# A change to a kernel

A Trainium2 kernel in raw Bass. Each change is traced through the code before it is run; then its result is given, and at the end why.

## The inputs

From the reference program:

~~~python
kernel_name = 'mk_hybrid_d2_jaxref_r8_6a40ac'
~~~

The reference program's inputs, by name, type and shape:

~~~text
L0_attn_a_x: float32 [1, 2048, 128]
L0_attn_a_W_r: float32 [128, 128]
L0_attn_a_W_k: float32 [128, 128]
L0_attn_a_W_v: float32 [128, 128]
L0_attn_a_W_w: float32 [128, 128]
L0_attn_a_W_o: float32 [128, 128]
L0_attn_a_u: float32 [16, 8]
L0_attn_a_tm_r: float32 [128]
L0_attn_a_tm_k: float32 [128]
L0_attn_a_tm_v: float32 [128]
L0_attn_a_tm_w: float32 [128]
L0_attn_a_ln_w: float32 [8]
L0_attn_a_ln_b: float32 [8]
L0_attn_b_W_qkv: float32 [384, 128]
L0_attn_b_W_out: float32 [128, 128]
L0_ffn_Wg: float32 [128, 8]
L0_ffn_bg: float32 [8]
L0_ffn_W1: float32 [8, 128, 256]
L0_ffn_b1: float32 [8, 256]
L0_ffn_W2: float32 [8, 256, 128]
L0_ffn_b2: float32 [8, 128]
L1_attn_a_W_q: float32 [128, 128]
L1_attn_a_W_k: float32 [128, 128]
L1_attn_a_W_v: float32 [128, 128]
L1_attn_a_b_q: float32 [128]
L1_attn_a_b_k: float32 [128]
L1_attn_a_b_v: float32 [128]
L1_attn_b_wq: float32 [128, 1024]
L1_attn_b_wk_down: float32 [128, 64]
L1_attn_b_wv_down: float32 [128, 64]
L1_attn_b_wk_up: float32 [32, 128]
L1_attn_b_wv_up: float32 [32, 128]
L1_attn_b_wo: float32 [1024, 128]
L1_ffn_W1: float32 [128, 512]
L1_ffn_b1: float32 [512]
L1_ffn_W2: float32 [512, 128]
L1_ffn_b2: float32 [128]
L1_ffn_ln_gamma: float32 [128]
L1_ffn_ln_beta: float32 [128]
L1_ffn_Wr: float32 [128, 8]
L1_ffn_br: float32 [8]
~~~

## The kernel

This version passes the check below. Parts that the changes do not touch are left out, as marked.

~~~python
from contextlib import ExitStack
import numpy as np
import concourse.bass as bass
from concourse import mybir
F32 = mybir.dt.float32
BF16 = mybir.dt.bfloat16
I32 = mybir.dt.int32
ALU = mybir.AluOpType
ACT = mybir.ActivationFunctionType
AX = mybir.AxisListType
RADD = bass.bass_isa.ReduceOp.add
P = 128
T = 2048
NT = T // P
CH = 512
NC = T // CH
TPC = CH // P
MASKED = -1.0e30
LOWEST = -3.0e38
# ... lines 20 to 45 left out
class Kernel:
# ... lines 47 to 49 left out
        sb = self.sb
        self.X = sb("X", [P, NT, P])
# ... lines 52 to 60 left out
        self.den_rope = self.cst[:, 3 * P:4 * P]
        self.den_latent = self.cst[:, 4 * P:5 * P]
        self.mask_qk = sb("mask_qk", [P, P], BF16)
        self.mask_kq = sb("mask_kq", [P, P], BF16)
        self.identb = sb("identb", [P, P], BF16)
        self.onesb = sb("onesb", [P, P], BF16)
        self.eps = sb("eps", [P, 1])
        self.PS = ctx.enter_context(nc.psum_tensor("PS", [P, 8, CH], F32))
    def sb(self, name, shape, dt=F32, ctx=None):
        return (ctx or self.ctx).enter_context(self.nc.sbuf_tensor("sb_" + name, shape, dt))
# ... lines 71 to 73 left out
    def bank(self, b, cols=CH):
        return self.PS[:, b, 0:cols]
N_CST = 5 + 8 + 2
class NormMemory:
    def __init__(self, k):
# ... lines 79 to 82 left out
        self.uses = 0
# ... lines 84 to 88 left out
        self.steps = k.sem("ln_steps")
# ... lines 90 to 97 left out
class RouterMemory:
    def __init__(self, k):
# ... lines 100 to 102 left out
        self.exps = k.sem("router_exps")
        self.steps = k.sem("router_steps")
        self.uses = self.step_count = 0
# ... lines 106 to 109 left out
class LayerNorm(Stage):
    def __init__(self, k, src, dst, dst_t, src_ready, gamma=None, beta=None, banks=(0, 1, 2, 3)):
        self.k, self.src, self.dst, self.dst_t = k, src, dst, dst_t
# ... lines 113 to 122 left out
    def vector(self, v):
        m, first = self.mem, self.use * (NT + 1)
        for c in range(NC):
            for sem, val in self.src_ready(c):
                v.wait_ge(sem, val)
            for n in range(c * TPC, (c + 1) * TPC):
                v.bn_stats(m.stats[:, n, :], self.src[:, n, :]).then_inc(m.steps, 1)
        for n in range(NT):
            v.wait_ge(m.steps, first + n + 1)
# ... lines 132 to 134 left out
        v.reciprocal(m.rstd[:, :], m.sd[:, :]).then_inc(m.steps, 1)
        v.wait_ge(m.steps, first + NT + 1)
# ... lines 137 to 148 left out
    def scalar(self, s):
# ... lines 150 to 152 left out
        for c in range(NC):
            s.wait_ge(m.turned, self.chunk_ready(c))
            out = self.dst_t[:, 1 + c * CH:1 + (c + 1) * CH]
            if self.gamma is None:
                s.activation(out, self.k.bank(self.banks[c]), ACT.Copy).then_inc(m.ready, 1)
# ... lines 158 to 160 left out
class Setup:
    def __init__(self, k):
        self.k = k
        sb = k.sb
# ... lines 165 to 169 left out
        self.steps = k.sem("setup_steps")
# ... lines 171 to 188 left out
        k.wqkvT = sb("wqkvT", [P, 5, P])
        k.woutT = sb("woutT", [P, 4, P])
# ... lines 191 to 197 left out
        sb = lambda n, sh, dt=F32: self.k.sb(n, sh, dt, ctx)
        self.k.wT = sb("wT", [P, 5, P])
        self.k.wvrep = sb("wvrep", [P, 8, P])
        self.rows = sb("rows", [32, P])
# ... lines 202 to 254 left out
    def sync(self, sp):
        sp.dma_start(self.k.X[:, :, :], self.k.d["L0_attn_a_x"][0].rearrange("(n p) d -> p n d", p=P)) \
            .then_inc(self.loaded_x, 16)
        for dst, src in self.loads():
            sp.dma_start(dst, src).then_inc(self.loaded, 16)
# ... lines 260 to 273 left out
    def tensor(self, pe):
        k = self.k
        pe.wait_ge(self.loaded, self.n_loaded)
        pe.wait_ge(self.steps, 1)
        n = 0
        for ins_, _ in self.groups():
# ... lines 280 to 287 left out
        ins = pe.transpose(k.PS[:, n % 2, 64:96], self.rows[:, :], k.cst[0:32, 0:32])
# ... lines 289 to 304 left out
        k, ch = self.k, Chain(v, self.steps)
# ... lines 306 to 312 left out
        for _, out in self.groups():
# ... lines 314 to 346 left out
def split_rows(ch, v, full, rest, part, out, k):
    for r in range(3):
        src = full if r == 0 else rest
# ... lines 350 to 356 left out
class Perturb:
    def __init__(self, k):
        self.k = k
        sb = k.sb
        self.steps = k.sem("perturb_steps")
# ... lines 362 to 380 left out
    def gpsimd(self, g):
        k = self.k
        ch = Chain(g, self.steps)
# ... lines 384 to 391 left out
        for out, src in ((self.a[:, 0, :], k.w1[:, 0, :]), (self.a[:, 1, :], w2), (self.ab[:, :], k.b1[:, 0, :]),
                         (self.ac[:, :], k.b1col[:, 0:1])):
# ... lines 394 to 397 left out
        g.sem_clear(self.steps)
        with g.Fori(0, 31):
# ... lines 400 to 422 left out
            g.sem_clear(self.steps)
        ch = Chain(g, self.steps)
        th = self.found[:, :].bitcast(F32)
        for i, (a, src, out) in enumerate(((self.a[:, 0, :], k.w1[:, 0, :], k.w1[:, 1, :]),
                                           (self.a[:, 1, :], w2, k.w1b[:, 1, :, :].rearrange("p m d -> p (m d)")),
                                           (self.ab[:, :], k.b1[:, 0, :], k.b1[:, 1, :]),
                                           (self.ac[:, :], k.b1col[:, 0:1], k.b1col[:, 1:2]))):
# ... lines 430 to 447 left out
        ch = Chain(v, self.rows_split)
# ... lines 449 to 455 left out
class Rwkv(Stage):
# ... lines 457 to 480 left out
        self.steps = s("steps")
        self.zeroed = s("zeroed")
    def alloc(self, ctx):
        sb = lambda n, sh: self.k.sb("rw_" + n, sh, ctx=ctx)
# ... lines 485 to 497 left out
    def vector(self, v):
# ... lines 499 to 502 left out
        def turn(c):
# ... lines 504 to 508 left out
            before = self.ht[:, bass.ds(c * CH, CH)]
# ... lines 510 to 527 left out
            v.tensor_tensor(self.o[:, :], self.o[:, :], k.bank(6), ALU.add).then_inc(self.o_sb, 1)
            v.wait_ge(self.mean, c + 1)
            v.tensor_tensor(self.oc[:, :], self.o[:, :], k.bank(1), ALU.subtract).then_inc(self.centred, 1)
# ... lines 531 to 541 left out
    def scalar(self, s):
        k = self.k
        s.wait_ge(k.setup.ready, 1)
        def turn(c):
            s.wait_ge(self.gated, c)
            for i, (out, f, kw) in enumerate(((self.r, ACT.Sigmoid, {}), (self.kk, ACT.Copy, {}),
                                              (self.v, ACT.Copy, {}), (self.w, ACT.Sigmoid, {}))):
                s.wait_ge(self.projected, c * 4 + i + 1)
                s.activation(out[:, :], k.bank(i), f, **kw).then_inc(self.taken, 1)
            s.activation(self.ek[:, :], k.bank(1), ACT.Exp, bias=k.vec[:, 4:5]).then_inc(self.taken, 1)
            for j in range(8):
# ... lines 553 to 555 left out
                s.activation(self.vj[:, b, :], k.bank(4 + b), ACT.Copy).then_inc(self.vrep_used[b], 1)
# ... lines 557 to 559 left out
            s.activation(self.sd[:, :], k.bank(2), ACT.Sqrt, bias=k.eps[:, :]).then_inc(self.dev, 1)
        each(s, NC, turn)
    def gpsimd(self, g):
        def turn(c):
            for j in range(8):
# ... lines 565 to 567 left out
                g.wait_ge(self.steps, c * self.STEPS + (3 + j - 1 if j >= 2 else 0))
                g.tensor_tensor(self.kvj[:, b, :], self.kk[:, :], self.vj[:, b, :], ALU.mult).then_inc(self.kv[b], 1)
        each(g, NC, turn)
    def tensor(self, pe):
        k = self.k
        pe.wait_ge(self.ln.ready, self.ln.all_ready)
        def turn(c):
# ... lines 575 to 579 left out
            def values(j):
# ... lines 581 to 588 left out
            pe.matmul(k.bank(0), k.group_sum, self.rk[:, :], start=True, stop=True).then_inc(self.bonus, 1)
# ... lines 590 to 597 left out
            pe.matmul(k.bank(1), k.group_mean, self.o[:, :], start=True, stop=True).then_inc(self.mean, 1)
            pe.wait_ge(self.squared, c + 1)
            pe.matmul(k.bank(2), k.group_mean, self.sq[:, :], start=True, stop=True).then_inc(self.var, 1)
# ... lines 601 to 606 left out
class Experts(Stage):
# ... lines 608 to 620 left out
    def tensor(self, pe):
        k, E, M = self.k, self.E, self.M
        uses = E * M // 4
        for sem, val in [*self.router.banks_free(), *self.needs]:
            pe.wait_ge(sem, val)
        def turn(c):
            x = self.ht[:, bass.ds(1 + c * CH, CH)]
            def hidden(e):
                for m in range(M):
                    b, n = (e * M + m) % 4, (e * M + m) // 4
                    pe.wait_ge(self.hid_used[b], self.hid0 + c * uses + n)
                    pe.matmul(k.bank(b), self.w1(e, m), x, start=True, stop=True).then_inc(self.hid[b], 1)
            def output(e):
# ... lines 634 to 638 left out
                for m in range(M):
                    q, n = (e * M + m) % 4, (e * M + m) // 4
                    pe.wait_ge(self.hid_used[q], self.hid0 + c * uses + n + 1)
# ... lines 642 to 652 left out
    def scalar(self, s):
        k, E, M = self.k, self.E, self.M
        uses = E * M // 4
        for sem, val in self.needs:
            s.wait_ge(sem, val)
        def turn(c):
            for e in range(E):
                s.wait_ge(self.out[e % 2], self.out0 + c * (E // 2) + e // 2)
                for m in range(M):
                    b, n = (e * M + m) % 4, (e * M + m) // 4
                    s.wait_ge(self.hid[b], self.hid0 + c * uses + n + 1)
                    s.activation(self.g[:, e % 2, m, :], k.bank(b), self.func, bias=self.b1(e, m)) \
                        .then_inc(self.hid_used[b], 1)
        each(s, NC, turn)
    def vector(self, v):
        k, E = self.k, self.E
        def turn(c):
            for e in range(E):
# ... lines 671 to 674 left out
                for i in range(TPC):
                    xi = k.X[:, bass.ds(c * TPC + i, 1), :]
# ... lines 677 to 682 left out
        each(v, NC, turn)
    def x_ready(self, c):
        return [(self.ready, self.ready0 + c + 1)]
class Router(Stage):
    def __init__(self, k, name, ht, ln, w, bias, top2):
        self.k, self.ht, self.ln, self.w, self.bias, self.top2 = k, ht, ln, w, bias, top2
        m = k.router_mem
        self.logits, self.shifted, self.exps, self.steps, self.read = m.logits, m.shifted, m.exps, m.steps, m.read
        self.nth, self.step0 = m.uses + 1, m.step_count
        m.uses += 1
# ... lines 693 to 700 left out
    def scalar(self, s):
        m = self.k.router_mem
        s.wait_ge(self.shifted, self.nth)
        s.activation(m.p[:, :, :], m.p[:, :, :], ACT.Exp, scale=0.2 if self.top2 else 1.0).then_inc(self.exps, 1)
    def banks_free(self):
        return [(self.read, self.nth)]
    def vector(self, v):
        k, m, ch = self.k, self.k.router_mem, Chain(v, self.steps, self.step0)
# ... lines 709 to 715 left out
        ch(v.tensor_reduce(m.a[:, :, :], m.p[:, :, :], AX.X, ALU.max))
        v.tensor_tensor(m.p[:, :, :], m.p[:, :, :], col(m.a[:, :, :]), ALU.subtract).then_inc(self.shifted, 1)
        v.wait_ge(self.exps, self.nth)
        ch(v.tensor_reduce(m.a[:, :, :], m.p[:, :, :], AX.X, ALU.add))
        ch(v.reciprocal(m.a[:, :, :], m.a[:, :, :]))
        ch(v.tensor_tensor(m.p[:, :, :], m.p[:, :, :], col(m.a[:, :, :]), ALU.mult))
        if not self.top2:
            ch(v.tensor_copy(k.gates[:, :, 0:1], m.p[:, :, 0:1]))
            ch(v.tensor_reduce(k.gates[:, :, 1:2], m.p[:, :, 1:8], AX.X, ALU.add))
# ... lines 725 to 728 left out
        for r in range(2):
            sel = m.sel[:, r, :, :]
            ch(v.tensor_reduce(m.a[:, :, :], m.left[:, :, :], AX.X, ALU.max))
            ch(v.tensor_tensor(sel, m.left[:, :, :], col(m.a[:, :, :]), ALU.is_equal))
            ch(v.tensor_tensor(sel, sel, order, ALU.mult))
            ch(v.tensor_reduce(m.a[:, :, :], sel, AX.X, ALU.max))
            ch(v.tensor_tensor(sel, sel, col(m.a[:, :, :]), ALU.is_equal))
            if r == 0:
                ch(v.scalar_tensor_tensor(m.left[:, :, :], sel, -2.0, m.left[:, :, :], ALU.mult, ALU.add))
        ch(v.tensor_tensor(m.sel[:, 0, :, :], m.sel[:, 0, :, :], m.sel[:, 1, :, :], ALU.add))
        ch(v.tensor_tensor(m.p[:, :, :], m.p[:, :, :], m.sel[:, 0, :, :], ALU.mult))
        ch(v.tensor_reduce(m.a[:, :, :], m.p[:, :, :], AX.X, ALU.add))
        ch(v.tensor_scalar(m.a[:, :, :], m.a[:, :, :], 1e-9, None, ALU.add))
        ch(v.reciprocal(m.a[:, :, :], m.a[:, :, :]))
# ... lines 743 to 749 stand in the diff
        self.sources, self.blocks, self.rows, self.kheads = sources, blocks, rows, kheads
        self.value_w, self.vheads, self.vdim, self.scale = value_w, vheads, vdim, scale
        self.den, self.wout, self.nb, self.scratch, self.rotate = den, wout, blocks_out, scratch, rotate
        self.NP = 1 + max(b[0] for b in blocks[0])
        s = lambda n: k.sem(name + "_" + n)
        self.filled = s("filled")
        self.table = s("table")
        self.projected = s("projected")
        self.split = s("split")
        self.stored = [s(f"stored{i}") for i in range(len(sources))]
        self.steps = s("steps")
# ... lines 761 to 768 stand in the diff
        self.exps = [s(f"exps{p}") for p in range(2)]
        self.weighted = s("weighted")
        self.moved = s("moved")
        self.normed = s("normed")
        self.ready = s("ready")
        self.units = [(c, kj) for c in range(NC) for kj in range((c + 1) * TPC)]
        self.plan = self.make_plan()
    def alloc(self, ctx):
        sb = lambda n, sh, dt=F32: self.k.sb(self.name + "_" + n, sh, dt, ctx)
# ... lines 778 to 787 stand in the diff
        with ExitStack() as c:
            self.PT = self.k.sb(self.name + "_PT", [P, 2, 4, CH], F32, c)
        with ExitStack() as c:
            self.parts = self.k.sb(self.name + "_parts", [P, 2, 3, CH], BF16, c)
# ... lines 792 to 823 stand in the diff
        q0 = max(0, kj - c * TPC) * P
        return g, c, kj, q0
    def chunk(self, g, c):
        return g * NC + c
    def tensor(self, pe):
        k, ns = self.k, len(self.sources)
        pe.wait_ge(self.ln.ready, self.ln.all_ready)
        def turn(c):
            for i, (w, partner, m) in enumerate(self.sources):
# ... lines 833 to 839 left out
                if partner is not None:
                    ins = pe.matmul(k.PS[0:m, b + 1, :], partner, h, start=True, stop=True)
                ins.then_inc(self.projected, 1)
        each(pe, NC, turn)
        pe.wait_ge(self.filled, 1)
        for c in range(NC):
            pe.wait_ge(self.values, max(0, c - 1))
            for i in range(TPC):
                n = c * TPC + i
# ... lines 849 to 886 stand in the diff
            pe.wait_ge(self.moved, n + 1)
            return pe.matmul(k.bank(bank), self.den, self.O[:, n % 2, blk, :], start=True, stop=True)
        _, g, c = item
        n = self.chunk(g, c)
        pe.wait_ge(self.normed, self.nb * (n + 1))
        for i in range(TPC):
            for blk in range(self.nb):
# ... lines 894 to 921 stand in the diff
        g, c, kj, q0 = self.unit(u)
# ... lines 923 to 933 stand in the diff
            b, p0 = self.o_bank(n, j)
            v = self.V[:, kj, (4 * g + j) if self.vheads > 4 else g, :]
            ins = pe.matmul(k.PS[p0:p0 + self.vdim + 1, b, q0:CH], v, self.PT[:, u % 2, j, q0:CH],
                            start=(kj == 0), stop=(kj == last))
        ins.then_inc(self.weighted, 1)
    def scalar(self, s):
        k, v = self.k, self.vdim
        s.wait_ge(self.filled, 1)
        for c in range(NC):
            s.wait_ge(self.vproj, c + 1)
            s.activation(self.V[:, c * TPC:(c + 1) * TPC, :, 0:v],
                         k.PS[:, 4 + c % 2, :].rearrange("p (n d) -> p n d", n=TPC)[:, :, 0:self.vheads * v]
                         .rearrange("p n (h d) -> p n h d", h=self.vheads), ACT.Copy).then_inc(self.values, 1)
        total = self.NQ * len(self.units)
        for sem in self.stored:
            s.wait_ge(sem, 16 * NC)
        for u in range(total + 1):
            if u < total:
                _, _, _, q0 = self.unit(u)
                if u >= 2:
                    s.wait_ge(self.weighted, u - 1)
                for p in range(2):
                    s.wait_ge(self.scores[p], u + 1)
                    s.activation(self.PT[:, u % 2, 2 * p:2 * p + 2, q0:CH], k.PS[:, 2 * p:2 * p + 2, q0:CH],
                                 ACT.Exp, scale=self.scale).then_inc(self.exps[p], 1)
            if u:
                g, c, kj, _ = self.unit(u - 1)
                if kj == (c + 1) * TPC - 1:
                    n = self.chunk(g, c)
# ... lines 963 to 976 stand in the diff
            ch = Chain(v, self.steps, 3 + c * per)
            if self.rotate:
                v.wait_ge(self.table, 16 * c + 16)
            for i, (w, partner, m) in enumerate(self.sources):
                b = 2 * (i % 2)
                x, y, part = self.x[0:m, :], self.y[0:m, :], self.parts[0:m, i % 2, :, :]
                v.wait_ge(self.projected, c * ns + i + 1)
                if partner is not None:
# ... lines 985 to 993 left out
                ch(v.tensor_copy(part[:, 0, :], x))
                ch(v.tensor_tensor(x, x, part[:, 0, :], ALU.subtract))
                ch(v.tensor_copy(part[:, 1, :], x))
                v.tensor_tensor(part[:, 2, :], x, part[:, 1, :], ALU.subtract).then_inc(self.split, 1)
                v.wait_ge(self.split, c * ns + i + 1)
            assert ch.n == per, ch.n
        each(v, NC, turn)
        ch = Chain(v, self.steps, 3 + NC * per)
        ring = 0
# ... lines 1003 to 1046 stand in the diff
            _, g, c = item
# ... lines 1048 to 1054 stand in the diff
    def stacks(self, g):
        out = []
        qb, kb = self.blocks
        for j in range(4):
            for pas, row, parts, rep, rows in qb:
                out.append(self.stack(self.Q[:, g % 2, j, pas, :], row, parts, rep, rows, *self.q_source(g, j)))
        for j in range(self.kheads):
            for pas, row, parts, rep, rows in kb:
                out.append(self.stack(self.K[:, g % 2, j, pas, :], row, parts, rep, rows, *self.k_source(g, j)))
        return out
    def stack(self, dst, row, parts, rep, rows, src, r0):
        if rep == 1 and len(parts) == 1:
            return dst[row:row + rows, :], self.scratch[src, parts[0], r0:r0 + rows, :]
        if rep > 1:
            return (dst[row:row + rep * rows, :],
                    self.scratch[src, parts[0]:parts[0] + 1, r0:r0 + rows, :].broadcast_to([rep, rows, T]))
        n = len(parts)
        return dst[row:row + n * rows, :], self.scratch[src, 0:n, r0:r0 + rows, :]
# ... lines 1073 to 1077 left out
    def stack_dmas(self):
        return 4 * len(self.blocks[0]) + self.kheads * len(self.blocks[1])
    def sync(self, sp):
        ns = len(self.sources)
        if self.rotate:
            sp.wait_ge(self.ln.ready, self.ln.all_ready)
        for c in range(NC):
            if self.rotate:
                sp.wait_ge(self.split, c * ns)
                sp.dma_start(self.tab[:, :, :], self.k.d["rotation"][:, :, c * CH:(c + 1) * CH]).then_inc(self.table, 16)
            for i, (w, partner, m) in enumerate(self.sources):
                sp.wait_ge(self.split, c * ns + i + 1)
                sp.dma_start(self.scratch[i, :, 0:m, c * CH:(c + 1) * CH].rearrange("a p t -> p a t"),
# ... lines 1091 to 1107 stand in the diff
        s = lambda n: k.sem(name + "_" + n)
        self.projected = s("projected")
        self.q_ready = s("q_ready")
        self.k_ready = s("k_ready")
        self.vproj = s("vproj")
        self.values = s("values")
        self.tile = s("tile")
        self.scores = s("scores")
        self.maxima = s("maxima")
        self.exps = s("exps")
        self.turned = s("turned")
        self.moved = s("moved")
        self.weighted = s("weighted")
        self.added = s("added")
        self.steps = s("steps")
        self.scale = float(P ** -0.5)
    def alloc(self, ctx):
        sb = lambda n, sh, dt=F32: self.k.sb(self.name + "_" + n, sh, dt, ctx)
# ... lines 1126 to 1131 left out
        self.neg = sb("neg", [P, 2])
        self.sum = sb("sum", [P, 2])
        self.rec = sb("rec", [P, 2])
    def tensor(self, pe):
        k = self.k
        pe.wait_ge(self.ln.ready, self.ln.all_ready)
        def turn(c):
            pe.wait_ge(self.q_ready, c)
            pe.wait_ge(self.k_ready, c)
            for i in range(2):
                ins = pe.matmul(k.bank(i), k.w3[:, i, :], k.HT[:, bass.ds(1 + c * CH, CH)], start=True, stop=True)
            ins.then_inc(self.projected, 1)
        each(pe, NC, turn)
        for c in range(NC):
            if c >= 2:
                pe.wait_ge(self.values, c - 1)
# ... lines 1148 to 1154 left out
        pe.wait_ge(self.values, NC)
        def scores(i, b):
            pe.wait_ge(self.tile, i + 1)
            pe.wait_ge(self.exps, i)
            for c in range(NC):
                ins = pe.matmul(k.bank(c), self.qi[:, b, :], self.kT[:, c * CH:(c + 1) * CH], start=True, stop=True)
            ins.then_inc(self.scores, 1)
        def weigh(i, b):
            pe.wait_ge(self.exps, i + 1)
            for q in range(NC):
                if q < 2:
                    pe.wait_ge(self.moved, i * NC)
                else:
                    pe.wait_ge(self.moved, i * NC + q - 1)
# ... lines 1169 to 1173 left out
            for n in range(NT):
                if n % TPC == 0:
                    pe.wait_ge(self.moved, i * NC + n // TPC + 1)
                ins = pe.matmul(k.PS[:, 6 + b, 0:P], self.pT[:, n, :], self.v[:, n, :],
                                start=(n == 0), stop=(n == NT - 1))
            ins.then_inc(self.weighted, 1)
        scores(0, 0)
        def turn(t):
            scores(2 * t + 1, 1)
            weigh(2 * t, 0)
            scores(2 * t + 2, 0)
            weigh(2 * t + 1, 1)
        each(pe, NT // 2 - 1, turn)
        scores(NT - 1, 1)
        weigh(NT - 2, 0)
        weigh(NT - 1, 1)
    def scalar(self, s):
        k = self.k
        def turn(c):
            s.wait_ge(self.projected, c + 1)
            s.activation(self.qT[:, bass.ds(c * CH, CH)], k.bank(0), ACT.Identity, bias=k.vec[:, 7:8]) \
# ... lines 1195 to 1197 left out
        def tile(i, b):
            s.activation(self.qi[:, b, :], self.qT[:, bass.ds(i * P, P)], ACT.Copy).then_inc(self.tile, 1)
        def exps(i, b):
            s.wait_ge(self.maxima, i + 1)
            s.activation(self.pr[:, b, :], k.PS[:, 0:NC, :].rearrange("p c n -> p (c n)"), ACT.Exp,
                         bias=self.neg[:, b:b + 1], scale=self.scale, accum_out=self.sum[:, b:b + 1]) \
                .then_inc(self.exps, 1)
        def move(i, b):
            for q in range(NC):
                s.wait_ge(self.turned, i * NC + q + 1)
                if q == 0:
                    s.wait_ge(self.weighted, i)
                s.activation(self.pT[:, q * TPC:(q + 1) * TPC, :],
                             k.bank(4 + q % 2).rearrange("p (n d) -> p n d", n=TPC), ACT.Copy) \
                    .then_inc(self.moved, 1)
# ... lines 1213 to 1215 left out
        def turn(t):
# ... lines 1217 to 1226 left out
    def vector(self, v):
        k = self.k
        def turn(c):
# ... lines 1230 to 1233 left out
        for c in range(NC):
            v.wait_ge(self.vproj, c + 1)
            v.tensor_tensor(self.v[:, c * TPC:(c + 1) * TPC, :],
                            k.bank(4 + c % 2).rearrange("p (n d) -> p n d", n=TPC),
                            k.bv[:, :].rearrange("p (a d) -> p a d", a=1).broadcast_to([P, TPC, P]), ALU.add) \
                .then_inc(self.values, 1)
        def maxima(i, b, first=0):
            v.wait_ge(self.scores, i + 1)
            v.tensor_reduce(self.neg[:, b:b + 1], k.PS[:, 0:NC, :].rearrange("p c n -> p (c n)"), AX.X, ALU.max,
                            negate=True).then_inc(self.steps, 1)
            v.wait_ge(self.steps, first + 2 * i)
            v.tensor_scalar(self.neg[:, b:b + 1], self.neg[:, b:b + 1], self.scale, None, ALU.mult) \
                .then_inc(self.maxima, 1)
        def add(i, b):
            v.wait_ge(self.weighted, i + 1)
            v.reciprocal(self.rec[:, b:b + 1], self.sum[:, b:b + 1]).then_inc(self.steps, 1)
            v.wait_ge(self.steps, 2 * i + 3)
            xi = k.X[:, bass.ds(i, 1), :].rearrange("p a d -> p (a d)")
            v.scalar_tensor_tensor(xi, k.PS[:, 6 + b, 0:P], self.rec[:, b:b + 1], xi, ALU.mult, ALU.add) \
                .then_inc(self.added, 1)
        maxima(0, 0, first=1)
        def turn(t):
            maxima(2 * t + 1, 1)
            add(2 * t, 0)
            maxima(2 * t + 2, 0)
            add(2 * t + 1, 1)
        each(v, NT // 2 - 1, turn)
        maxima(NT - 1, 1)
        add(NT - 2, 0)
        i = NT - 1
        v.wait_ge(self.weighted, i + 1)
        v.reciprocal(self.rec[:, 1:2], self.sum[:, 1:2]).then_inc(self.steps, 1)
        v.wait_ge(self.steps, 2 * NT)
        v.scalar_tensor_tensor(k.X[:, i, :], k.PS[:, 7, 0:P], self.rec[:, 1:2], k.X[:, i, :], ALU.mult, ALU.add) \
# ... lines 1268 to 1272 left out
def constants():
    c = np.zeros((P, CST_COLS), np.float32)
    r = np.arange(P)
    c[:, 0:P] = np.eye(P)
    same = (r[:, None] // 8 == r[None, :] // 8).astype(np.float32)
# ... lines 1278 to 1283 left out
    c[:, 13 * P:14 * P] = np.where(r[None, :] > r[:, None], MASKED, 0.0)
    c[:, 14 * P:15 * P] = np.where(r[:, None] > r[None, :], MASKED, 0.0)
    c[:, CST_ORDER:] = 8 - np.arange(8)
    return c
def rotation():
    freqs = (np.float32(1.0) / np.float32(10000.0) ** (np.arange(0, 8, 2, dtype=np.float32) / np.float32(8))) \
        .astype(np.float32)
    ang = np.outer(freqs, np.arange(T, dtype=np.float32)).astype(np.float32)
    p = np.arange(P)
    a = ang[(p % 8) // 2]
    sign = np.where(p % 2 == 0, -1.0, 1.0).astype(np.float32)[:, None]
    return np.ascontiguousarray(np.stack([np.cos(a), sign * np.sin(a)], axis=1).astype(np.float32))
# ... lines 1296 to 1302 left out
def build(nc, d, upto=8, start=0):
    with ExitStack() as ctx:
# ... lines 1305 to 1309 left out
        def norm():
            ln = LayerNorm(k, k.X, k.H, k.HT, x_ready)
            stages.append(ln)
# ... lines 1313 to 1316 left out
            e = Experts(k, name, ln.dst_t, ln, r, lambda e, m: k.w0[:, e, m * P:(m + 1) * P],
                        lambda e, m: k.w0b[:, e, m, :], lambda e, m: k.b0[:, e, m:m + 1], k.seed0, ACT.Gelu, 8, 2)
            with ExitStack() as arena:
                e.alloc(arena)
            stages.extend([r, e])
            return e.x_ready
        def rope_attention():
# ... lines 1324 to 1330 stand in the diff
            stages.append(a)
            return a.x_ready
        def rwkv():
            ln = norm()
            rw = Rwkv(k, ln.dst_t, ln)
            with ExitStack() as arena:
                k.setup.alloc(arena)
                rw.alloc(arena)
            stages.append(rw)
# ... lines 1340 to 1343 left out
        def full_attention():
# ... lines 1345 to 1348 left out
            stages.append(a)
            return a.x_ready
        def experts1(name, first):
            with ExitStack() as arena:
# ... lines 1353 to 1355 left out
                if first:
                    stages.append(PerturbedRows(perturb))
# ... lines 1358 to 1366 left out
        def latent_attention():
# ... lines 1368 to 1372 left out
            a = CausalHeads(k, "latent", ln, 2, sources + [(k.wkv[:, :, :].rearrange("p a l -> p (a l)"), None, P)], (qb, kb), 96, 1,
                            k.wkv[:, 1, :], 2, 32, float(P ** -0.5), k.den_latent, k.wy, 2, d["latent_parts"], False)
            with ExitStack() as arena:
                a.alloc(arena)
            stages.append(a)
# ... lines 1378 to 1386 left out
        def _(sp):
            k.setup.sync(sp)
            for s in stages:
                s.sync(sp)
            for c in range(NC):
                for sem, val in x_ready(c):
                    sp.wait_ge(sem, val)
                sp.dma_start(out[:, c * TPC:(c + 1) * TPC, :], k.X[:, c * TPC:(c + 1) * TPC, :]) \
                    .then_inc(stored, 16)
            sp.wait_ge(stored, 16 * NC)
        @block.gpsimd
        def _(g):
# ... lines 1399 to 1404 left out
        def _(pe):
# ... lines 1406 to 1409 left out
        def _(act):
# ... lines 1411 to 1413 left out
        def _(v):
# ... lines 1415 to 1434 left out
~~~

## The check

Each version is built for the chip and then run in the instruction-level simulator with its race detector on. The run must end, and the outputs must be finite and agree with the reference within bounds. A version can fail by a data race, a semaphore race, a deadlock, NaN or inf, wrong values, a read of memory that it has not written, or a refusal by the build. The simulator fills memory that was never written with NaN and refuses most reads of bytes that still belong to an earlier tile.

## Change 1, to the kernel above

~~~diff
--- before.py
+++ after.py
@@ -743,7 +743,8 @@
         ch(v.tensor_tensor(k.gates[:, :, :], m.p[:, :, :], col(m.a[:, :, :]), ALU.mult))
         assert ch.n == 22, ch.n
 class CausalHeads(Stage):
-    LAG = 5
+    AHEAD = 3
+    RATE = 4.5
     def __init__(self, k, name, ln, quads, sources, blocks, rows, kheads, value_w, vheads, vdim, scale, den, wout,
                  blocks_out, scratch, rotate):
         self.k, self.name, self.ln, self.NQ = k, name, ln, quads
@@ -761,8 +762,9 @@
         self.vproj = s("vproj")
         self.values = s("values")
         self.stacked = [s(f"stacked{b}") for b in range(2)]
-        self.ring_full = [s(f"ring_full{b}") for b in range(2)]
-        self.ring_free = [s(f"ring_free{b}") for b in range(2)]
+        self.R = 4 - blocks_out
+        self.ring_full = [s(f"ring_full{b}") for b in range(self.R)]
+        self.ring_free = [s(f"ring_free{b}") for b in range(self.R)]
         self.maxima = s("maxima")
         self.max_rows = [s(f"max_rows{b}") for b in range(2)]
         self.scores = [s(f"scores{p}") for p in range(2)]
@@ -778,10 +780,10 @@
         self.Q = sb("Q", [P, 2, 4, self.NP, T], BF16)
         self.K = sb("K", [P, 2, self.kheads, self.NP, T], BF16)
         self.V = sb("V", [P, NT, self.vheads, self.vdim + 1])
-        self.mp = sb("mp", [P, 4, NT, NC])
-        self.neg = sb("neg", [P, 2, NT])
-        self.negp = sb("negp", [P, 2, 3, NT], BF16)
-        self.negT = sb("negT", [3 * NT, 2, P], BF16)
+        self.mp = sb("mp", [P, 2, NC, 4, TPC])
+        self.neg = sb("neg", [P, 2, 4, TPC])
+        self.negp = sb("negp", [P, 2, 4, 3, TPC], BF16)
+        self.negT = sb("negT", [3 * 4 * TPC, 2, P], BF16)
         self.O = sb("O", [P, 2, self.nb, CH])
         self.On = sb("On", [P, 2, self.nb, CH])
         self.rec = sb("rec", [P, CH])
@@ -792,32 +794,63 @@
             self.x = self.k.sb(self.name + "_x", [P, CH], F32, c)
             self.y = self.k.sb(self.name + "_y", [P, CH], F32, c)
             self.tab = self.k.sb(self.name + "_tab", [P, 2, CH], F32, c)
+    def chunk_maxima(self, g, c):
+        items = []
+        for i in range(TPC):
+            for kc in range(c + 1):
+                share = 1 if kc < c else TPC // (i + 1)
+                items += [("max", g, c, i, kc, tuple(range(j, j + share))) for j in range(0, 4, share)]
+        return items
     def make_plan(self):
-        def maxima(g):
-            items = []
-            for j in range(4):
-                mine = [("max", g, j, i, kc) for i in range(NT) for kc in range(i // TPC + 1)]
-                if j:
-                    mine.insert(6, ("turn", g, j - 1))
-                items += mine
-            return items + [("turn", g, 3)]
         n = len(self.units)
-        steps = [[] for _ in range(self.NQ * n + 4)]
+        total = self.NQ * n
+        items, due = [], []
         for g in range(self.NQ):
-            if g + 1 < self.NQ:
-                items = maxima(g + 1)
-                slots = n - self.LAG - 1
-                for i, it in enumerate(items):
-                    steps[g * n + self.LAG + i * slots // len(items)].append(it)
+            for c in range(NC):
+                items += self.chunk_maxima(g, c)
+                due.append((g * n + self.units.index((c, 0)), len(items)))
+        def wanted(u):
+            late = max(min(d, np.ceil(d - self.RATE * max(0, first - self.AHEAD - u))) for first, d in due)
+            steady = (due[-1][1] - start) * u / (due[-1][0] - self.AHEAD)
+            return int(min(len(items), max(late, start + steady)))
+        start = 0
+        start = wanted(0)
+        steps = [[] for _ in range(total + 5)]
+        turn_at = dict((d, (i // NC, i % NC)) for i, (u, d) in enumerate(due))
+        up_front, pending = [], []
+        done = 0
+        for u in range(-1, total):
+            mine = steps[u] if u >= 0 else up_front
+            for i in range(max(2, wanted(u + 1) - done)):
+                if pending and (i > pending[0][0] or done == len(items)):
+                    mine.append(("turn",) + pending.pop(0)[1])
+                if done < wanted(u + 1):
+                    mine.append(items[done])
+                    done += 1
+                    if done in turn_at:
+                        pending.append((i + 2, turn_at[done]))
+            pending = [(0, at) for _, at in pending]
+        for g in range(self.NQ):
             for c in range(NC):
                 end = g * n + self.units.index((c, (c + 1) * TPC - 1))
                 steps[end + 2] += [("sum", g, c, b) for b in range(self.nb)]
                 steps[end + 3] += [("out", g, c)]
-        plan = [(None, it) for it in maxima(0)]
-        for u, items in enumerate(steps):
-            plan.append((u, None))
-            plan += [(None, it) for it in items]
+        plan = [(None, it) for it in up_front]
+        for u, mine in enumerate(steps):
+            a, b = (len(mine) + 3) // 4, (len(mine) + 1) // 2
+            ring = lambda part: [(None, it) for it in part]
+            if u < total:
+                plan.append((u, "scores0"))
+            plan += ring(mine[:a])
+            if u < total:
+                plan.append((u, "scores1"))
+            plan += ring(mine[a:b])
+            if 1 <= u <= total:
+                plan.append((u - 1, "weighted"))
+            plan += ring(mine[b:])
         return plan
+    def ring_bank(self, ring):
+        return ring % self.R, ring // self.R
     def unit(self, u):
         g, i = divmod(u, len(self.units))
         c, kj = self.units[i]
@@ -849,38 +882,42 @@
                 ins = pe.matmul(k.PS[:, 4 + c % 2, i * P:i * P + self.value_w.shape[-1]],
                                 k.HT[:, 1 + n * P:1 + (n + 1) * P], self.value_w, start=True, stop=True)
             ins.then_inc(self.vproj, 1)
+        pe.wait_ge(self.values, NC)
         ring = 0
-        done = 0
         for u, item in self.plan:
-            if u is not None:
-                if u < self.NQ * len(self.units):
-                    self.pe_scores(pe, u)
-                if 1 <= u <= self.NQ * len(self.units):
-                    self.pe_weighted(pe, u - 1)
-                continue
-            b = ring % 2
-            pe.wait_ge(self.ring_free[b], ring // 2)
-            self.pe_item(pe, item, 6 + b).then_inc(self.ring_full[b], 1)
-            ring += 1
+            if item == "scores0":
+                self.pe_scores(pe, u, 0)
+            elif item == "scores1":
+                self.pe_scores(pe, u, 1)
+            elif item == "weighted":
+                self.pe_weighted(pe, u)
+            else:
+                b, uses = self.ring_bank(ring)
+                pe.wait_ge(self.ring_free[b], uses)
+                self.pe_item(pe, item, 4 + self.nb + b).then_inc(self.ring_full[b], 1)
+                ring += 1
     def pe_item(self, pe, item, bank):
         k, kind = self.k, item[0]
         if kind == "max":
-            _, g, j, i, kc = item
+            _, g, c, i, kc, heads = item
             pe.wait_ge(self.stacked[g % 2], 16 * self.stack_dmas * (g // 2 + 1))
-            w = min(CH, (i + 1) * P - kc * CH)
-            diag = kc == i // TPC
-            ins = pe.matmul(k.PS[:, bank, 0:w], self.Q[0:self.rows, g % 2, j, 0, i * P:(i + 1) * P],
-                            self.K[0:self.rows, g % 2, j % self.kheads, 0, kc * CH:kc * CH + w],
-                            start=True, stop=not diag)
-            if diag:
-                ins = pe.matmul(k.PS[:, bank, w - P:w], k.identb[:, :], k.mask_qk[:, :], start=False, stop=True)
+            w = CH if kc < c else (i + 1) * P
+            q0 = c * CH + i * P
+            for x, j in enumerate(heads):
+                at = x * w
+                ins = pe.matmul(k.PS[:, bank, at:at + w], self.Q[0:self.rows, g % 2, j, 0, q0:q0 + P],
+                                self.K[0:self.rows, g % 2, j % self.kheads, 0, kc * CH:kc * CH + w],
+                                start=True, stop=kc < c)
+                if kc == c:
+                    ins = pe.matmul(k.PS[:, bank, at + w - P:at + w], k.identb[:, :], k.mask_qk[:, :],
+                                    start=False, stop=True)
             return ins
         if kind == "turn":
-            _, g, j = item
-            n = 4 * g + j
+            _, g, c = item
+            n = self.chunk(g, c)
             pe.wait_ge(self.maxima, n + 1)
-            return pe.transpose(k.PS[:, bank, :].bitcast(BF16)[0:3 * NT, 0:P],
-                                self.negp[:, n % 2, :, :].rearrange("p r n -> p (r n)"), k.identb[:, :])
+            return pe.transpose(k.PS[:, bank, :].bitcast(BF16)[0:3 * 4 * TPC, 0:P],
+                                self.negp[:, n % 2, :, :, :].rearrange("p j r i -> p (j r i)"), k.identb[:, :])
         if kind == "sum":
             _, g, c, blk = item
             n = self.chunk(g, c)
@@ -894,28 +931,28 @@
                 ins = pe.matmul(k.PS[:, bank, i * P:(i + 1) * P], self.On[:, n % 2, blk, i * P:(i + 1) * P],
                                 self.wout[:, g * self.nb + blk, :], start=(blk == 0), stop=(blk == self.nb - 1))
         return ins
-    def pe_scores(self, pe, u):
+    def pe_scores(self, pe, u, p):
         k = self.k
         g, c, kj, q0 = self.unit(u)
-        for b in range(2):
-            pe.wait_ge(self.max_rows[b], 16 * 2 * (g + 1))
+        n = self.chunk(g, c)
+        if p == 0 and kj == 0:
+            pe.wait_ge(self.max_rows[n % 2], 16 * 4 * (n // 2 + 1))
         if u == 0:
             pe.wait_ge(self.split, NC * len(self.sources))
-        for p in range(2):
-            pe.wait_ge(self.exps[p], u)
-            for j in (2 * p, 2 * p + 1):
-                diag = kj >= c * TPC
-                for m in range(self.NP):
-                    r = self.rows + (3 if m == 0 else 0)
-                    ins = pe.matmul(k.PS[:, j, q0:CH], self.K[0:r, g % 2, j % self.kheads, m, kj * P:(kj + 1) * P],
-                                    self.Q[0:r, g % 2, j, m, c * CH + q0:(c + 1) * CH],
-                                    start=(m == 0), stop=(m == self.NP - 1 and not diag))
-                if diag:
-                    ins = pe.matmul(k.PS[:, j, q0:q0 + P], k.identb[:, :], k.mask_kq[:, :], start=False, stop=True)
-            ins.then_inc(self.scores[p], 1)
+        pe.wait_ge(self.exps[p], u)
+        for j in (2 * p, 2 * p + 1):
+            diag = kj >= c * TPC
+            for m in range(self.NP):
+                r = self.rows + (3 if m == 0 else 0)
+                ins = pe.matmul(k.PS[:, j, q0:CH], self.K[0:r, g % 2, j % self.kheads, m, kj * P:(kj + 1) * P],
+                                self.Q[0:r, g % 2, j, m, c * CH + q0:(c + 1) * CH],
+                                start=(m == 0), stop=(m == self.NP - 1 and not diag))
+            if diag:
+                ins = pe.matmul(k.PS[:, j, q0:q0 + P], k.identb[:, :], k.mask_kq[:, :], start=False, stop=True)
+        ins.then_inc(self.scores[p], 1)
     def o_bank(self, n, j):
         if self.nb == 1:
-            return 4 + n % 2, 32 * j
+            return 4, 32 * j
         return 4 + j // 2, 64 * (j % 2)
     def pe_weighted(self, pe, u):
         k = self.k
@@ -923,11 +960,8 @@
         n = self.chunk(g, c)
         last = (c + 1) * TPC - 1
         if kj == 0:
-            before = n - 1 if self.nb == 1 else n
-            if before > 0:
-                pe.wait_ge(self.moved, before)
-        if u == 0:
-            pe.wait_ge(self.values, NC)
+            if n > 0:
+                pe.wait_ge(self.moved, n)
         for p in range(2):
             pe.wait_ge(self.exps[p], u + 1)
         for j in range(4):
@@ -963,14 +997,13 @@
                     s.wait_ge(self.weighted, u)
                     if n >= 2:
                         s.wait_ge(self.normed, self.nb * (n - 1))
-                    b = 4 + n % 2 if self.nb == 1 else 4
-                    s.activation(self.O[:, n % 2, :, :], k.PS[:, b:b + self.nb, :], ACT.Copy).then_inc(self.moved, 1)
+                    s.activation(self.O[:, n % 2, :, :], k.PS[:, 4:4 + self.nb, :], ACT.Copy).then_inc(self.moved, 1)
     def vector(self, v):
         k, ch, ns = self.k, Chain(v, self.steps), len(self.sources)
         v.wait_ge(self.ln.ready, self.ln.all_ready)
         ch(v.memset(self.K[:, :, :, 0, :], 1.0))
         ch(v.memset(self.V[:, :, :, self.vdim:self.vdim + 1], 1.0))
-        ch(v.memset(self.mp[:, :, :, :], LOWEST))
+        ch(v.memset(self.Q[64:self.rows, :, :, 0, :], 0.0))
         v.memset(k.PS[:, 4:6, :], 0.0).then_inc(self.filled, 1)
         per = sum((3 if partner is not None else 1) + 3 for _, partner, _ in self.sources)
         def turn(c):
@@ -1003,44 +1036,51 @@
         for u, item in self.plan:
             if u is not None:
                 continue
-            b = ring % 2
-            v.wait_ge(self.ring_full[b], ring // 2 + 1)
-            self.dve_item(v, ch, item, 6 + b, ring)
+            b, uses = self.ring_bank(ring)
+            v.wait_ge(self.ring_full[b], uses + 1)
+            self.dve_item(v, ch, item, 4 + self.nb + b, ring)
             ring += 1
-    def turned_at(self, g, j):
-        items = [it for _, it in self.plan if it is not None]
-        return items.index(("turn", g, j))
+    def turned_at(self, g, c):
+        items = [it for u, it in self.plan if u is None]
+        return items.index(("turn", g, c))
     def dve_item(self, v, ch, item, bank, ring):
-        k, kind, free = self.k, item[0], self.ring_free[ring % 2]
+        k, kind = self.k, item[0]
+        b, uses = self.ring_bank(ring)
+        free = self.ring_free[b]
         if kind == "max":
-            _, g, j, i, kc = item
-            w = min(CH, (i + 1) * P - kc * CH)
-            v.tensor_reduce(self.mp[:, j, i, kc:kc + 1], k.PS[:, bank, 0:w], AX.X, ALU.max).then_inc(free, 1)
-            if (i, kc) == (NT - 1, NC - 1):
-                n = 4 * g + j
-                neg, part = self.neg[:, n % 2, :], self.negp[:, n % 2, :, :]
-                v.wait_ge(free, ring // 2 + 1)
-                v.wait_ge(self.ring_free[1 - ring % 2], (ring + 1) // 2)
-                ch(v.tensor_reduce(neg, self.mp[:, j, :, :], AX.X, ALU.max, negate=True))
+            _, g, c, i, kc, heads = item
+            n = self.chunk(g, c)
+            w = CH if kc < c else (i + 1) * P
+            v.tensor_reduce(self.mp[:, n % 2, kc, heads[0]:heads[-1] + 1, i],
+                            k.PS[:, bank, 0:len(heads) * w].rearrange("p (h k) -> p h k", h=len(heads)), AX.X, ALU.max) \
+                .then_inc(free, 1)
+            if (i, kc, heads[-1]) == (TPC - 1, c, 3):
+                neg, part = self.neg[:, n % 2, :, :], self.negp[:, n % 2, :, :, :]
+                for back in range(self.R):
+                    if ring >= back:
+                        b, uses = self.ring_bank(ring - back)
+                        v.wait_ge(self.ring_free[b], uses + 1)
+                ch(v.tensor_reduce(neg, self.mp[:, n % 2, 0:c + 1, :, :].rearrange("p k j i -> p j i k"), AX.X, ALU.max,
+                                   negate=True))
                 if n >= 2:
-                    v.wait_ge(self.max_rows[n % 2], 16 * (n // 2))
-                ch(v.tensor_copy(part[:, 0, :], neg))
-                ch(v.tensor_tensor(neg, neg, part[:, 0, :], ALU.subtract))
-                ch(v.tensor_copy(part[:, 1, :], neg))
-                v.tensor_tensor(part[:, 2, :], neg, part[:, 1, :], ALU.subtract).then_inc(self.maxima, 1)
+                    v.wait_ge(self.max_rows[n % 2], 16 * 4 * (n // 2))
+                ch(v.tensor_copy(part[:, :, 0, :], neg))
+                ch(v.tensor_tensor(neg, neg, part[:, :, 0, :], ALU.subtract))
+                ch(v.tensor_copy(part[:, :, 1, :], neg))
+                v.tensor_tensor(part[:, :, 2, :], neg, part[:, :, 1, :], ALU.subtract).then_inc(self.maxima, 1)
         elif kind == "turn":
-            _, g, j = item
-            n = 4 * g + j
+            _, g, c = item
+            n = self.chunk(g, c)
             if n >= 2:
-                v.wait_ge(self.max_rows[n % 2], 16 * (n // 2))
-            v.tensor_copy(self.negT[:, n % 2, :], k.PS[:, bank, :].bitcast(BF16)[0:3 * NT, 0:P]).then_inc(free, 1)
+                v.wait_ge(self.max_rows[n % 2], 16 * 4 * (n // 2))
+            v.tensor_copy(self.negT[:, n % 2, :], k.PS[:, bank, :].bitcast(BF16)[0:3 * 4 * TPC, 0:P]).then_inc(free, 1)
         elif kind == "sum":
             _, g, c, blk = item
             n = self.chunk(g, c)
             if self.nb * n + blk:
                 v.wait_ge(self.normed, self.nb * n + blk)
             v.reciprocal(self.rec[:, :], k.bank(bank)).then_inc(free, 1)
-            v.wait_ge(free, ring // 2 + 1)
+            v.wait_ge(free, uses + 1)
             v.tensor_tensor(self.On[:, n % 2, blk, :], self.O[:, n % 2, blk, :], self.rec[:, :], ALU.mult) \
                 .then_inc(self.normed, 1)
         else:
@@ -1048,7 +1088,7 @@
             xc = k.X[:, c * TPC:(c + 1) * TPC, :]
             v.tensor_tensor(xc, xc, k.bank(bank).rearrange("p (n d) -> p n d", n=TPC), ALU.add).then_inc(free, 1)
             if g == self.NQ - 1:
-                v.wait_ge(free, ring // 2 + 1)
+                v.wait_ge(free, uses + 1)
                 v.sem_inc(self.ready, 1)
     def x_ready(self, c):
         return [(self.ready, c + 1)]
@@ -1091,17 +1131,23 @@
                              self.parts[0:m, i % 2, :, :]).then_inc(self.stored[i], 16)
         for sem in self.stored:
             sp.wait_ge(sem, 16 * NC)
+        sp.wait_ge(self.filled, 1)
+        self.load_stacks(sp, 0)
+        self.load_stacks(sp, 1)
         for g in range(self.NQ):
-            if g >= 2:
-                sp.wait_ge(self.weighted, (g - 1) * len(self.units))
-            for dst, src in self.stacks(g):
-                sp.dma_start(dst, src).then_inc(self.stacked[g % 2], 16)
-            for j in range(4):
-                ring = self.turned_at(g, j)
-                sp.wait_ge(self.ring_free[ring % 2], ring // 2 + 1)
-                n = 4 * g + j
-                sp.dma_start(self.Q[self.rows:self.rows + 3, g % 2, j, 0, :],
-                             self.negT[:, n % 2, :]).then_inc(self.max_rows[n % 2], 16)
+            for c in range(NC):
+                if c == NC - 1 and 2 <= g + 1 < self.NQ:
+                    sp.wait_ge(self.weighted, g * len(self.units))
+                    self.load_stacks(sp, g + 1)
+                n = self.chunk(g, c)
+                b, uses = self.ring_bank(self.turned_at(g, c))
+                sp.wait_ge(self.ring_free[b], uses + 1)
+                for j in range(4):
+                    sp.dma_start(self.Q[self.rows:self.rows + 3, g % 2, j, 0, c * CH:(c + 1) * CH],
+                                 self.negT[3 * TPC * j:3 * TPC * (j + 1), n % 2, :]).then_inc(self.max_rows[n % 2], 16)
+    def load_stacks(self, sp, g):
+        for dst, src in self.stacks(g):
+            sp.dma_start(dst, src).then_inc(self.stacked[g % 2], 16)
 class FullHead(Stage):
     def __init__(self, k, name, ln):
         self.k, self.name, self.ln = k, name, ln
@@ -1324,7 +1370,7 @@
             ln = norm()
             blocks = ([(0, 24 * a, [a], 3, 8) for a in range(3)], [(0, 24 * a, [0, 1, 2], 1, 8) for a in range(3)])
             a = CausalHeads(k, "rope", ln, 4, [(k.wqkvT[:, i, :], k.wqkvT[:, 3 + i, :], P) for i in range(2)],
-                            blocks, 72, 4, k.wqkvT[:, 2, :], 16, 8, float(8 ** -0.5), k.den_rope, k.woutT, 1,
+                            blocks, 96, 4, k.wqkvT[:, 2, :], 16, 8, float(8 ** -0.5), k.den_rope, k.woutT, 1,
                             d["rope_parts"], True)
             with ExitStack() as arena:
                 a.alloc(arena)
~~~

### Trace

1. The diff, in order.
 - `LAG` becomes `AHEAD`, `RATE`.
 - `R = 4 - blocks_out` ring semaphores replace two pairs.
 - `mp`, `neg`, `negp`, `negT` are reshaped per chunk.
 - `chunk_maxima`, `make_plan` and `ring_bank` are rewritten or new.
 - `tensor` waits `values` before the ring and takes three kinds of unit entry.
 - `max` items pack heads into one bank; `turn` is per (g, c).
 - `pe_scores` takes `p` and waits `max_rows` per chunk.
 - `o_bank` and the scalar copy use bank 4 only when `nb` is 1.
 - `mp`'s memset goes; `Q[64:rows]` is zeroed.
 - `dve_item` follows the new shapes.
 - `sync` loads groups 0 and 1 first, then later groups at the last chunk, with four small DMAs per chunk.
 - Rope `rows` goes from 72 to 96.

2. PSUM banks. Rope has nb=1, so R=3 and ring banks are 4+1+b = 5, 6, 7; outputs use 4. Latent has nb=2, so R=2, with ring banks 6, 7 and outputs 4, 5. Scores keep 0 to 3. Does ring bank 5 in rope meet the value projection, which uses `4 + c % 2`? PE now runs `pe.wait_ge(self.values, NC)` before any ring item, so ACT's reads of 4 and 5 are complete. Closed by that line.

3. Packing. With TPC=4 the diagonal shares are i=0: 4 heads of 128, i=1: 2 of 256, i=2: 1 of 384, i=3: 1 of 512. Each bank holds at most 512 fp32. Does a second head's `start=True` harm the first? By the Trainium skill's PSUM page, it clears bits of the bank, not data; the first head's mask matmul has already been issued, and TensorE matmuls complete in program order. The first sum is therefore whole, and columns are disjoint. DVE reads exactly `len(heads) * w` columns, all written.

4. `mp` without its memset. Chunk c writes kc 0..c, all four heads, all i: for c=0, kc=0 only. The final reduce reads `0:c + 1`, so nothing unwritten is read. The input is [P,4,4,c+1] and the output [P,4,4]. It comes at (3, c, head 3), the last item of `chunk_maxima`. Before it, the loop over `back` waits the latest R ring entries, covering every bank's last DVE increment; DVE is FIFO, so earlier reduces are complete. The rebound `uses` is not read again in that branch.

5. Transpose and row DMA. `negp` flattens as (j r i), 48 columns; `negT` rows for head j are 12j..12j+11, row r*4+i. The destination is [3,512], flat order r, i, q; the source is [12,128], the same order; 1536 elements each. The destination columns `c*CH` match query tile i of chunk c.

6. `max_rows` counts. Four DMAs of 16 per chunk, alternating by n%2. Scores for n=0 wait 64, n=7 waits 64*4=256, n=15 waits 512. Could chunk n+2 fill chunk n's count? Turn n+2 on DVE waits 64*((n+2)//2), all of n's increments, before writing `negT`; its DMA follows that. No mixing occurs. The same wait guards `negp` against overwrite.

7. Rows 96. Who writes Q rows 72..95 for rope? `v.memset(self.Q[64:self.rows, :, :, 0, :], 0.0)` covers partitions 64..95, both buffers and all heads. K pass 0 is ones everywhere, so those rows add zero; rows 96..98 hold the maxima against ones. Stacks later write rows 64..71; does that DMA race the memset? `sp.wait_ge(self.filled, 1)` and the earlier `stored` waits, which come after DVE's split, order it. Chain's body is left out, but three chained steps remain, matching `3 + c * per`. Latent has rows 96 already, and its stacks overwrite after the same wait. Rope NP is 1, so no second pass reads unwritten rows.

8. The plan, rope. Chunk sizes are 11, 27, 43, 59, so 140 per group, 560 in all. Units are 40 per group; chunk starts 0, 4, 12, 24. `wanted(0)`: the limits are 11, 34, 41, 46, giving start=46; the slope is 514/141=3.645. Up front, the turns of chunks 0 and 1 enter at i=13 and i=40, before unit 0. Chunk (0,2), due at 81, is done at step 8, its turn in step 9, before unit 12. Chunk (1,3), due at 280 for unit 64, is done at step 60, turn in step 61. The last chunk ends by step 140, before unit 144.

9. Can sync's new wait deadlock? For g=1, c=3 it waits `weighted` 40, then loads group 2. PE first needs group 2 at item 281, about step 64, while unit 39's weighting sits in step 40. Turn (1,3) is needed at unit 64, also later than 40. For group 3, item 421 comes near step 102 and the wait is for 80. DVE's end of (2,1) waits for (1,3)'s rows, whose turn is in step 61. Latent has two groups and no such load. No cycle appears.

10. Reloading buffers. Load g+1 overwrites the buffer of g-1 after all g-1 weightings, which follow its scores and maxima on PE. The row DMAs of g-1 were awaited by those scores. A row DMA writes partitions 96..98 of one chunk while max matmuls read 0..95, and scores of another chunk read other columns.

11. Single output bank. PE's first weighting of chunk n waits `moved` n. ACT does exps(e+1), then the copy after `weighted` e+1; PE's scores for e+1 precede weighting e, and the next scores need only exps. The sum at e+2 waits for that copy, and ACT's `normed` wait concerns chunk n-2. The order is free of a cycle. `On` overwrite follows DVE's consumption of out n-2 in ring order.

12. Legality and space. The memset starts at partition 64 with 32 partitions; GpSimd does not touch PSUM. `mp` shrinks from 1024 to 512 bytes and the others are equal. Two semaphore pairs grow to three in rope; the total is not printed.

13. Forecast. No fault was found. The riskiest new access is the group-ahead stack load into a live double buffer, closed by `sp.wait_ge(self.weighted, g * len(self.units))` together with the plan's step numbers. Left-out helper code and the semaphore total leave some doubt; a pass is expected.

Verdict before the run: it passes the check (chance of passing: 84 in 100).

### Result

The version passed the check.

## Why change 1 passed

A near version deadlocked:

~~~text
DeadlockException: Deadlock detected!
simulate(): machine quiescent with 7 timeline(s) still parked — deadlock:
  Core 0: PE waits for SP, SP waits for DVE, DVE waits for PE.
  The program has branches, so an instruction said to be still to come may never run.
  Core 0: PE is stuck at I-2172 (EventSemaphore, just before kernel.py:949): rope_max_rows1 (Sem185) is 64 and must be >= 128. SP I-193 (DMACopy, kernel.py:1148) would add 16, but SP is stuck at it; 27 more instructions would add to it.
[cut]
~~~

From that version to this one:

~~~diff
--- before.py
+++ after.py
@@ -818,19 +818,17 @@
         steps = [[] for _ in range(total + 5)]
         turn_at = dict((d, (i // NC, i % NC)) for i, (u, d) in enumerate(due))
-        pending = []
-        up_front = []
+        up_front, pending = [], []
         done = 0
         for u in range(-1, total):
             mine = steps[u] if u >= 0 else up_front
-            while done < wanted(u + 1):
-                mine.append(items[done])
-                done += 1
-                if done in turn_at:
-                    pending.append([2, turn_at[done]])
-                else:
-                    for p in pending:
-                        p[0] -= 1
-                while pending and (pending[0][0] <= 0 or done == len(items)):
+            for i in range(max(2, wanted(u + 1) - done)):
+                if pending and (i > pending[0][0] or done == len(items)):
                     mine.append(("turn",) + pending.pop(0)[1])
+                if done < wanted(u + 1):
+                    mine.append(items[done])
+                    done += 1
+                    if done in turn_at:
+                        pending.append((i + 2, turn_at[done]))
+            pending = [(0, at) for _, at in pending]
         for g in range(self.NQ):
             for c in range(NC):
~~~

The turn of chunk 3 must reach PE before that chunk's first scores, in unit 24. Rope places 140 items for group 0. `wanted(20)` is 136 and `wanted(21)` is 140, so step 20 finishes them. `wanted` then stays at 140 through 26 (`int(46 + 514*26/141)`) and is 144 at 27.

Here `range(max(2, wanted(u + 1) - done))` still runs twice with no item to place in that step, and `pending` was reset to 0. Step 21 therefore emits `("turn", 0, 3)` at `i=1`, ahead of unit 24.

The near version looked at `pending` only inside `while done < wanted(u + 1)`, and held a turn until two further items were placed. Those come in step 26, after unit 24's scores on PE's in-order plan.

Its message agrees: `rope_max_rows1` is 64, chunk 1's four DMAs, and 128 is needed for n=3. PE waits for SP's row DMAs, SP for DVE's turn copy, and DVE for the ring entry that PE issues later. The rule comes from the code: a producer that stands behind its own consumer's wait on one queue cannot run.

On a chip. No chip run of this version is shown, and a pass in the simulator leaves that open.

The trace in hindsight. Step 8 came nearest: it checks turns against first use and rightly puts the (1,3) turn in step 61. It leaves out (0,3), the chunk that stalled in the near version, and does not credit the two idle trips.

Step 8 is false in "is done at step 8, its turn in step 9": the (0,3) limit gives `wanted(8)` = 82, so item 81 falls in step 7 and the turn in step 8, still before unit 12.

Step 7 rested on left-out lines for `Chain` and for latent's stacks, and step 12 on an unprinted semaphore total; the pass settles these for the simulator. Latent's plan was not traced by hand.

To carry over. When a schedule is rebuilt so that an action is delayed by counting later work, check the steps in which no new work is placed, for every chunk, and that the action still precedes its consumer's wait on the same queue.
